# A change to a kernel

A Trainium2 kernel in raw Bass. Each change is traced through the code before it is run; then its result is given, and at the end why.

## The kernel

This version passes the check below. Parts that the changes do not touch are left out, as marked.

~~~python
from contextlib import ExitStack
import concourse.bass as bass
import numpy as np
from concourse import mybir
F32 = mybir.dt.float32
I32 = mybir.dt.int32
BF16 = mybir.dt.bfloat16
ALU = mybir.AluOpType
ACT = mybir.ActivationFunctionType
AX = mybir.AxisListType
EXP_LN = "natural_log_exp_and_others"
P = 128
H = 128
S = 512
CH = S // P
NB = 8
NT = NB * CH
NVH, NKH, DK = 16, 8, 64
NG = 4
C64 = 64
NCHUNK = S // C64
NM = NB * NCHUNK
HALF = S // 2
NP = NVH // 2
E = 8
# ... lines 26 to 28 left out
DI, DS, DTR = 256, 16, 8
DB = DI // P
FF = 512
SCORE_BIG = 1e30
# ... lines 33 to 37 left out
    def __init__(self, sem, names, rounds=None):
        self.sem, self.names, self.n, self.first = sem, names, 0, None
# ... lines 40 to 44 left out
    def at(self, rnd, name):
        if self.first is None:
            return self.sem, rnd * len(self.names) + self.names.index(name) + 1
        begin, names = self.first[rnd]
        return self.sem, begin + names.index(name) + 1
    def give(self, rnd, name):
        self.n += 1
        assert self.at(rnd, name)[1] == self.n, (name, rnd, self.n)
        return self.sem
class Loads:
    def __init__(self, sem):
        self.sem, self.n = sem, 0
    def up(self):
        self.n += 16
        return self.sem, 16
    def now(self):
        return self.sem, self.n
class Ctx:
# ... lines 63 to 65 left out
    def sb(self, name, shape, dtype=F32):
        return self.stack.enter_context(self.nc.sbuf_tensor(name, shape, dtype))
    def sem(self, name):
# ... lines 69 to 71 left out
    def loads(self, name):
        return Loads(self.sem(name))
# ... lines 74 to 82 left out
        for sem, value in signals:
# ... lines 84 to 86 left out
def constants(C):
    nc, pool = C.nc, C.nc.gpsimd
    made = Loads(C.sem("const_made"))
    def wave():
        made.n += 1
        return made.sem
    for name, shape, value in (("ones", [P, P], 1.0), ("eps_ln", [P, 1], LN_EPS), ("eps_rms", [P, 1], DK * RMS_EPS), ("head_ones", [P, P], 0.0),
                               ("mask_wide", [P, P], 0.0), ("head_of", [P, NH1], HD ** -0.5)):
        C.w[name] = C.sb(name, shape)
        pool.memset(C.w[name][:, :], value).then_inc(wave(), 1)
    ones, head_ones, mask_wide, head_of = (C.w[n] for n in ("ones", "head_ones", "mask_wide", "head_of"))
    before = C.w["before"] = C.sb("before", [P, E, E])
# ... lines 99 to 105 left out
    for name, op, base, mult, step in (("ident", ALU.is_equal, 0, 1, -1), ("mask_strict", ALU.is_ge, -1, -1, 1)):
        C.w[name] = C.sb(name, [P, P])
        pool.affine_select(out=C.w[name][:, :], in_=ones[:, :], compare_op=op, fill=0.0, base=base,
                           pattern=[[step, P]], channel_multiplier=mult).then_inc(wave(), 1)
    ident = C.w["ident"]
# ... lines 111 to 117 left out
    pool.affine_select(out=mask_wide[:, :], in_=mask_wide[:, :], compare_op=ALU.is_ge, fill=-SCORE_BIG, base=0,
                       pattern=[[-1, P]], channel_multiplier=1).then_inc(wave(), 1)
    pool.affine_select(out=head_of[:, :], in_=head_of[:, :], compare_op=ALU.is_ge, fill=0.0, base=0,
                       pattern=[[-HD, NH1]], channel_multiplier=1).then_inc(wave(), 1)
    pool.wait_ge(*made.now())
    for name, src in (("ident16", ident), ("mask_neg", mask_wide)):
        C.w[name] = C.sb(name, [P, P], BF16)
        pool.tensor_copy(C.w[name][:, :], src[:, :]).then_inc(wave(), 1)
    pool.affine_select(out=head_of[:, :], in_=head_of[:, :], compare_op=ALU.is_ge, fill=0.0, base=HD - 1,
                       pattern=[[HD, NH1]], channel_multiplier=-1).then_inc(wave(), 1)
    pick3 = C.w["pick3"] = C.sb("pick3", [3 * 2 * DS, 2 * DS], BF16)
    pool.tensor_tensor(pick3[:, :], ident[0:96, 0:32], ident[0:96, 32:64], ALU.add).then_inc(wave(), 1)
    pool.wait_ge(*made.now())
    pool.tensor_tensor(pick3[:, :], pick3[:, :], ident[0:96, 64:96], ALU.add).then_inc(wave(), 1)
    return made
def delta_constants(C, made):
    pool, w = C.nc.gpsimd, C.w
    ident = w["ident"]
    def wave():
        made.n += 1
# ... lines 138 to 143 stand in the diff
    wide_o, wide_a = C.sb("wide_o", [P, P]), C.sb("wide_a", [P, P])
    pick = w["pick"] = C.sb("pick", [96, NVH, C64], BF16)
    minus = w["minus"] = C.sb("minus", [96, 2, NP, C64], BF16)
# ... lines 147 to 160 stand in the diff
                       pattern=[[1, P]], channel_multiplier=-1).then_inc(wave(), 1)
    pool.memset(reset[:, :].rearrange("p (c t) -> p c t", t=C64)[:, :, 0:1], 0.0).then_inc(wave(), 1)
    pool.wait_ge(*made.now())
# ... lines 164 to 176 stand in the diff
    for u in range(2):
        pool.tensor_scalar(minus[:, u, :, :], id32[0:96, u:NVH:2].unsqueeze(2).to_broadcast([96, NP, C64]), -1.0, None, ALU.mult).then_inc(wave(), 1)
def load_weights(C, ins, loads, names_shapes):
    for name, shape in names_shapes:
        C.w[name] = C.sb(name, shape)
        C.nc.sync.dma_start(C.w[name][tuple(slice(None) for _ in shape)], ins[name]).then_inc(*loads.up())
    return loads.now()
class Gates:
    PE = ["tr", "a", "b", "cols"]
    ACT = ["ln", "rs", "xn", "a", "b", "ea", "la", "eb", "lb", "beta", "eg", "kf", "cols"]
    DVE = (sum([[f"s{c}", f"v{c}"] for c in range(CH)], []) + [f"n{c}" for c in range(CH)]
           + ["aabs", "babs", "asp", "ag", "bmin", "lnb", "scan", "kf", "gb"])
    POOL = sum([[f"{x}hi", f"{x}r1", f"{x}r2", f"{x}m1", f"{x}m2", f"{x}rr", f"{x}lo"] for x in ("g", "b")], [])
    def __init__(self, C, dram):
        sb = C.sb
        self.x = [sb(f"g_x{i}", [P, CH, H]) for i in range(2)]
        self.xn_tok = sb("g_xn_tok", [P, CH, H])
        self.xn = [sb(f"g_xn{i}", [P, 3 + S]) for i in range(2)]
# ... lines 195 to 202 stand in the diff
        self.stored = C.loads("g_stored")
        self.zeroed = C.loads("g_zeroed")
        self.pe = C.steps("g_matmuls", self.PE)
        self.act = C.steps("g_activations", self.ACT)
        self.dve = C.steps("g_vectors", self.DVE)
        self.pool = C.steps("g_splits", self.POOL)
class Channels:
    PE = [f"x{i}" for i in range(16)] + [f"z{i}" for i in range(4)]
    ACT = [f"z{i}" for i in range(4)] + ["k", "q", "v0", "v1", "sz0", "sz1"]
# ... lines 212 to 248 stand in the diff
    def __init__(self, C, banks):
        sb = C.sb
        self.bank = banks
        self.eg = [sb(f"st_eg{i}", [P, NP, C64]) for i in range(3)]
        self.kg = [sb(f"st_kg{i}", [P, NP, C64]) for i in range(2)]
        self.qd = [sb(f"st_qd{i}", [P, NP, C64]) for i in range(2)]
        self.xp = sb("st_xp", [P, NP, C64])
        self.err = sb("st_err", [P, NP, C64])
# ... lines 257 to 260 left out
        last = NCHUNK - 1
# ... lines 262 to 265 left out
        self.zeroed = C.steps("st_zeroed", ["s"])
# ... lines 267 to 278 left out
        self.gates, self.half, self.solved, self.chained, self.blocks = -1, -1, [-1, -1], -1, -1
# ... lines 280 to 285 left out
def quarter(q):
    return slice(32 * q, 32 * q + 32)
def half(u):
    return slice(64 * u, 64 * u + 64)
BLOCKS = [NG + g for g in range(NG)] + list(range(NG)) + list(range(2 * NG, 4 * NG))
def project_pe(C, G, X, V, T, go):
    pe, w = C.nc.tensor, C.w
    ident = w["ident"]
# ... lines 294 to 299 left out
    for hf in range(2 * NB):
# ... lines 301 to 304 left out
        if hf % 2 == 0:
# ... lines 306 to 320 left out
            cols = bank[:, 0:NCHUNK * 3 * NP].rearrange("p (c k a) -> p c k a", c=NCHUNK, k=3)
            pe.wait_ge(*G.act.at(b, "kf"))
            for c in range(NCHUNK):
                tok = slice(c * C64, (c + 1) * C64)
                for u in range(2):
                    plus, minus = w["id32"][0:NVH, u:NVH:2], w["nid32"][0:NVH, u:NVH:2]
# ... lines 327 to 347 left out
        go.half = hf
        yield
def project_act(C, G, X, V, T, go):
    act, w = C.nc.scalar, C.w
    for hf in range(2 * NB):
# ... lines 353 to 355 left out
        if hf % 2 == 0:
# ... lines 357 to 397 left out
            if b >= 2:
                act.wait_ge(*V.dve.at(NCHUNK * (b - 1) - 1, "xp"))
                act.wait_ge(*V.pool.at(NCHUNK * (b - 1) - 2, "scd"))
                for t in T:
                    act.wait_ge(*t.dve.at(NCHUNK * (b - 1) // 2 - 1, "kd"))
            act.activation(G.cols[b % 2][:, :, :, :].rearrange("p c k a -> p (c k a)"), bank[:, 0:NCHUNK * 3 * NP],
                           ACT.Copy).then_inc(G.act.give(b, "cols"), 1)
# ... lines 405 to 410 left out
        for n in range(4):
# ... lines 412 to 414 left out
                act.wait_ge(*V.dve.at(4 * hf - 5, "h"))
            act.activation(X.sz[i][:, 2 * n:2 * n + 2, :].rearrange("p a t -> p (a t)"), bank[:, :], ACT.Copy).then_inc(X.act.give(hf, f"z{n}"), 1)
            if n % 2:
# ... lines 418 to 424 stand in the diff
        go.half = hf
        yield
def project_dve(C, G, X, V, T, go):
    dve, w = C.nc.vector, C.w
    for hf in range(2 * NB):
# ... lines 430 to 432 left out
        if hf % 2 == 0:
            x = G.x[b % 2]
            def sig(name):
                return G.dve.give(b, name)
            def was(name):
                return G.dve.at(b, name)
            dve.wait_ge(G.x_in[b % 2].sem, 16 * (b // 2 + 1))
# ... lines 440 to 465 left out
            dve.tensor_tensor(G.b[:, :], G.b[:, :], G.tb[:, :], ALU.subtract).then_inc(sig("lnb"), 1)
# ... lines 467 to 473 left out
            dve.tensor_tensor(G.ta[0:NVH, :].rearrange("p (c t) -> p c t", t=C64), g[:, :, C64 - 1:C64].to_broadcast([NVH, NCHUNK, C64]), g,
                              ALU.subtract).then_inc(sig("kf"), 1)
# ... lines 476 to 478 left out
            go.take()
            go.gates = b
            yield
# ... lines 482 to 496 stand in the diff
                dve.scalar_tensor_tensor(out=dst, in0=bank[:, j:j + HALF], scalar=cw[:, block, j:j + 1], in1=dst,
                                         op0=ALU.mult, op1=ALU.add).then_inc(X.dve.give(hf, f"c{n}{j}"), 1)
            if n % 2:
# ... lines 500 to 504 left out
        go.half = hf
        yield
def project_pool(C, G, X, V, T, go):
    pool = C.nc.gpsimd
# ... lines 509 to 520 stand in the diff
            yield
        if hf % 2 == 0:
            go.take()
# ... lines 524 to 529 left out
            def sig(name):
                return G.pool.give(b, name)
            def was(name):
                return G.pool.at(b, name)
            for x, src, dst, made in (("g", G.g, G.g3[b % 2], "kf"), ("b", G.b, G.b3[b % 2], "gb")):
                pool.wait_ge(*G.dve.at(b, made))
                if x == "g":
                    pool.wait_ge(*G.act.at(b, "eg"))
                    pool.wait_ge(*G.dve.at(b, "gb"))
# ... lines 539 to 558 stand in the diff
            go.gates = b
            yield
        for n in range(20):
# ... lines 562 to 564 left out
        go.half = hf
        yield
def project_sp(C, G, X, V, T, go, ins):
    sp = C.nc.sync
    for hf in range(2 * NB):
# ... lines 570 to 572 left out
        if hf % 2 == 0:
            for n in ((0, 1) if b == 0 else (b + 1,)):
                if n < NB:
                    if n >= 2:
                        sp.wait_ge(*G.dve.at(n - 2, f"n{CH - 1}"))
                    sp.dma_start(G.x[n % 2][:, :, :], ins["x"][n].rearrange("(c p) h -> p c h", p=P)).then_inc(*G.x_in[n % 2].up())
# ... lines 579 to 583 left out
            sp.dma_start(G.dram[b], G.eg[:, :]).then_inc(*G.stored.up())
# ... lines 585 to 590 left out
        go.half = hf
        yield
def chunk_of(m):
    b, c = m // NCHUNK, m % NCHUNK
    return b, c, (m // 4) % 2, (c % 4) * C64, c * C64
# ... lines 596 to 724 stand in the diff
    act = C.nc.scalar
    bx, by = T.bank
    for r in range(NM // 2):
# ... lines 728 to 764 stand in the diff
    dve = C.nc.vector
    bx, by = T.bank
    for r in range(NM // 2):
        m = 2 * r + T.n
        b, c, i, t0, s0 = chunk_of(m)
        while go.half < m // 4 or go.chained < m - 3:
            yield
        d = D[m % 3]
        def by_key(a):
# ... lines 774 to 806 stand in the diff
def solve_pool(C, G, X, V, D, T, go):
    pool, w = C.nc.gpsimd, C.w
    for r in range(NM // 2):
        m = 2 * r + T.n
# ... lines 811 to 822 stand in the diff
def state_pe(C, G, X, V, D, T, O, go):
    pe, w = C.nc.tensor, C.w
    bp, bq = V.bank
    for m in range(NM):
        b, c, i, t0, s0 = chunk_of(m)
# ... lines 828 to 833 left out
        else:
            pe.wait_ge(*V.zeroed.at(0, "s"))
        if m % 4 == 0:
            pe.wait_ge(*X.act.at(m // 4, "v1"))
        pe.wait_ge(*V.pool.at(m, "kg"))
        for p in range(NP):
            out = slice(p * C64, (p + 1) * C64)
            for u in range(2):
                pe.matmul(bp[half(u), out], v[half(u), p, t0:t0 + C64], w["nid64"][half(u), :], start=True, stop=False, skip_group_check=True)
            for u in range(2):
                x = pe.matmul(bp[half(u), out], V.kg[m % 2][half(u), p, :], s[half(u), p, :], start=False, stop=True, skip_group_check=True)
# ... lines 845 to 858 stand in the diff
        pe.wait_ge(*t.dve.at(r, "kd"))
        if c < NCHUNK - 1:
            for p in range(NP):
                for u in range(2):
                    x = pe.matmul(bp[half(u), p * C64:(p + 1) * C64], d.kdec[half(u), p, :], V.err[half(u), p, :], start=True, stop=True)
            x.then_inc(V.pe.give(m, "su"), 1)
        pe.wait_ge(*V.pool.at(m, "qd"))
# ... lines 866 to 885 left out
def state_dve(C, G, X, V, O, go):
    dve = C.nc.vector
    bp, bq = V.bank
# ... lines 889 to 891 left out
    for m in range(NM):
        b, c, i, t0, s0 = chunk_of(m)
        while not solved_through(go, m):
            yield
        cols = G.cols[b % 2]
        dve.wait_ge(*V.pe.at(m, "x"))
        dve.tensor_tensor(V.xp[:, :, :], pairs(bp), cols[:, c, 0, :].unsqueeze(2).to_broadcast([P, NP, C64]), ALU.mult).then_inc(V.dve.give(m, "xp"), 1)
# ... lines 899 to 917 left out
def state_pool(C, G, X, V, go):
    pool = C.nc.gpsimd
    for m in range(NM):
        b, c, i, t0, s0 = chunk_of(m)
        while not solved_through(go, m):
            yield
        def by_key(a):
            return a[:, :, :].rearrange("p (g j) t -> p g j t", j=2)
# ... lines 926 to 934 left out
        pool.tensor_tensor(by_key(V.qd[m % 2]), of_key(X.q[i]), by_key(eg), ALU.mult).then_inc(V.pool.give(m, "qd"), 1)
# ... lines 936 to 992 left out
        bank = into(O.dve.at(n, "s0"))
# ... lines 994 to 1029 left out
        bank = go.banks[go.take()]
        dve.wait_ge(*O.pe.at(n, "o"))
        dve.tensor_copy(C.s0[:, n, :], bank[:, 0:P]).then_inc(O.dve.give(n, "s0"), 1)
        go.blocks = n
        yield
def output_pool(C, V, O, go):
    pool = C.nc.gpsimd
    for n in range(NM // 2):
# ... lines 1038 to 1048 left out
        def scale(i):
# ... lines 1050 to 1065 left out
def layer0_delta(C, ins, gate_dram, made):
# ... lines 1067 to 1073 left out
    G, X, V, O = Gates(C, gate_dram), Channels(C), State(C, C.bank[4:6]), Output(C)
    T = [Solve(C, n, C.bank[2 * n:2 * n + 2]) for n in range(2)]
    D = [Solved(C, i) for i in range(3)]
# ... lines 1077 to 1079 left out
    nc.scalar.activation(w["neg_exp_a"][:, :], w["a_log3"][:, :], ACT.Exp).then_inc(prep.give(0, "exp"), 1)
    nc.vector.wait_ge(*loaded)
    nc.vector.wait_ge(*made.now())
# ... lines 1083 to 1087 left out
    nc.tensor.wait_ge(*made.now())
    nc.tensor.wait_ge(*prep.at(0, "out"))
    nc.gpsimd.wait_ge(*made.now())
# ... lines 1091 to 1094 left out
    in_turn([state_pool(C, G, X, V, go), *(solve_pool(C, G, X, V, D, t, go) for t in T), project_pool(C, G, X, V, T, go), output_pool(C, V, O, go)])
    go = Emitted(shared)
    in_turn([state_pe(C, G, X, V, D, T, O, go), *(solve_pe(C, G, X, D, t, go) for t in T), project_pe(C, G, X, V, T, go), output_pe(C, V, O, go)])
    go = Emitted(shared)
    in_turn([state_act(C, V, go), *(solve_act(C, G, X, V, D, t, go) for t in T), project_act(C, G, X, V, T, go), output_act(C, V, O, go)])
# ... lines 1100 to 1112 stand in the diff
def output_marks(go):
    for n in range(NM // 2):
        while go.chained < 2 * n + 1:
            yield
        for _ in range(4):
# ... lines 1118 to 1120 left out
class Mixture:
    PE = ["tr", "rt", "wtr", "db"]
    ACT = ["ln1", "rs1", "ln2", "rs2", "nx", "ex", "wt", "silu"]
    LN = lambda t: sum([[f"{t}s{c}", f"{t}a{c}"] for c in range(CH)], [])
    DVE = (LN("x") + [f"xn{c}" for c in range(CH)] + LN("y") + [f"yn{c}" for c in range(CH)] + ["lg"]
# ... lines 1126 to 1128 left out
        def sb(name, shape):
            return C.sb(f"m{n}_{name}", shape)
        self.bank = bank
# ... lines 1132 to 1141 left out
        self.pick = sb("pick", [P, CH, E])
        self.weight = sb("weight", [P, CH, E])
        self.red = sb("red", [P, CH])
        self.wt = sb("wt", [E, S])
# ... lines 1146 to 1157 left out
        self.bank, self.experts = banks, EXPERTS[n]
# ... lines 1159 to 1179 left out
    def sig(x):
        return prep.give(0, f"{name}_{x}")
    def was(x):
        return prep.at(0, f"{name}_{x}")
# ... lines 1184 to 1210 left out
    bank = M.bank
# ... lines 1212 to 1226 left out
        for _ in range(CH + 3):
# ... lines 1228 to 1259 left out
        for _ in range(CH + 1):
# ... lines 1261 to 1273 left out
def mixture_dve(C, M, X, n, go):
    dve, w = C.nc.vector, C.w
    for r, b in enumerate(range(n, NB, 2)):
        x = C.x_tok[:, b * CH:(b + 1) * CH, :]
        def sig(name):
            return M.dve.give(r, name)
        def was(name):
            return M.dve.at(r, name)
        for src, dst, t, rs in ((x, M.xn_tok, "x", "rs1"), (M.xn_tok, M.nx_tok, "y", "rs2")):
# ... lines 1283 to 1300 left out
        for c in range(CH):
            others = M.logit[:, c, :].unsqueeze(1).to_broadcast([P, E, E])
            rows = slice(c * E, (c + 1) * E)
# ... lines 1304 to 1306 left out
            dve.tensor_tensor(M.eq[:, rows, :], M.eq[:, rows, :], w["before"][:, :, :], ALU.mult).then_inc(sig(f"eb{c}"), 1)
# ... lines 1308 to 1323 left out
        dve.tensor_tensor(M.weight[:, :, :], M.weight[:, :, :], M.pick[:, :, :], ALU.mult).then_inc(sig("pick"), 1)
# ... lines 1325 to 1346 left out
        for _ in range(4 + CH + 3):
# ... lines 1348 to 1420 left out
        bank = X.bank[uses % 3]
# ... lines 1422 to 1435 left out
def expert_act(C, M, X, go):
    act, w = C.nc.scalar, C.w
    uses = 0
    for r, (b, e) in enumerate([(b, e) for b in range(NB) for e in X.experts]):
# ... lines 1440 to 1468 left out
        if kind == 0:
# ... lines 1470 to 1474 left out
            for m in range(FB):
                act.wait_ge(*X.dve.at(r, f"n{m}"))
                act.activation(X.h2[:, m, :], X.h2[:, m, :], ACT.Gelu, bias=w["ln0_b"][:, s, m:m + 1],
                               scale=w["ln0_g"][:, s, m:m + 1]).then_inc(X.act.give(r, f"g{m}"), 1)
# ... lines 1479 to 1526 left out
        bank = X.bank[uses % 3]
# ... lines 1528 to 1573 left out
    for name, shape in (("up_w", [P, E, F]), ("spec0_w", [P, 2, FB, F]), ("spec1a_w", [P, 2, FB, F // 2]), ("spec1b_w", [P, 2, FB // 2, F]),
                        ("down_w", [P, E, FB, H]), ("spec2_w", [P, 2, FB, F])):
        loaded[name] = load_weights(C, ins, C.loads(f"{name}_load"), [(name, shape)])
    M = [Mixture(C, n, C.bank[6 + n]) for n in range(2)]
    X = [ExpertLine(C, n, C.bank[3 * n:3 * n + 3]) for n in range(2)]
# ... lines 1579 to 1608 left out
def layer1_weights(C, ins):
    nc, w = C.nc, C.w
    loads = C.loads("weights1")
# ... lines 1612 to 1653 left out
        bank = C.bank[b % 2]
# ... lines 1655 to 1674 left out
def norms1_dve(C, R, N):
    dve, w = C.nc.vector, C.w
    for b in range(NB):
        rows = slice(b * CH, (b + 1) * CH)
        for src, dst, t, rs in ((C.x_tok[:, rows, :], R.xn1[:, rows, :], "x", "rs1"), (R.xn1[:, rows, :], N.n_tok, "y", "rs2")):
# ... lines 1680 to 1698 left out
        sb = C.sb
# ... lines 1700 to 1717 left out
        self.act = [C.steps(f"at_exps{a}", ["p0", "pt0", "p1", "p2", "pt2", "p3"]) for a in range(4)]
# ... lines 1719 to 1726 left out
def attention_pe(C, A, Z, T, go):
# ... lines 1728 to 1748 left out
    for b in range(NB):
        for i in range(CH):
            r, nk = b * CH + i, (i + 1) * P
            q_head, k, v = A.q_head[r % 2], A.k[b % 2], A.v[b % 2]
            for g in range(4):
                for stage in range(5):
                    for a in range(4):
                        h, sc = 4 * g + a, C.bank[a]
                        if stage == 0:
# ... lines 1758 to 1768 left out
                            pe.matmul(sc[:, i * P:nk], w["ident16"][:, :], w["mask_neg"][:, :], start=False, stop=True,
                                      skip_group_check=True).then_inc(A.pe[a].give(r, f"s{g}"), 1)
# ... lines 1771 to 1942 left out
    for n, _ in enumerate(line):
# ... lines 1944 to 1948 left out
        sb = C.sb
# ... lines 1950 to 1958 left out
        self.da = [sb(f"ss_da{i}", [P, S]) for i in range(4)]
        self.h = [sb(f"ss_h{i}", [P, S]) for i in range(4)]
        self.y = sb("ss_y", [P, DB, S])
        self.zeroed = C.loads("ss_zeroed")
# ... lines 1963 to 2020 left out
def state_space_act(C, A, Z, T, go):
    act, w = C.nc.scalar, C.w
    b5, b6 = C.bank[5], C.bank[6]
    for b in range(NB):
# ... lines 2025 to 2056 left out
        def decays(n):
            for m in range(DB):
# ... lines 2059 to 2061 left out
                act.activation(Z.da[(2 * n + m) % 4][:, :], Z.dt[:, m, :], ACT.Exp,
                               scale=w["neg_a1"][:, m, n:n + 1]).then_inc(Z.act.give(b, f"a{n}_{m}"), 1)
# ... lines 2064 to 2077 left out
        def sig(name):
            return Z.dve.give(b, name)
        def was(name):
            return Z.dve.at(b, name)
# ... lines 2082 to 2098 left out
        dve.tensor_copy(Z.bc3[:, :], Z.bc[:, :]).then_inc(sig("hi"), 1)
# ... lines 2100 to 2152 left out
    for buf in Z.raw:
# ... lines 2154 to 2158 left out
        for _ in range(2 * DB + 2 + DB):
# ... lines 2160 to 2185 left out
    pe, w, bank = C.nc.tensor, C.w, C.bank[7]
# ... lines 2187 to 2230 left out
    act, w, bank = C.nc.scalar, C.w, C.bank[7]
# ... lines 2232 to 2253 left out
    dve, w, bank = C.nc.vector, C.w, C.bank[7]
# ... lines 2255 to 2258 left out
        rows = slice(b * CH, (b + 1) * CH)
# ... lines 2260 to 2293 left out
        sb = C.sb
# ... lines 2295 to 2300 left out
        self.low = sb("sl_low", [P, 1])
        self.high = sb("sl_high", [P, 1])
# ... lines 2303 to 2314 left out
        self.last = C.steps("sl_last", ["rest"] + [f"ex{x}" for x in range(E)] + ["pos"] + [f"at{x}" for x in range(E)] + ["mine", "slot", "done"])
        self.last_pe = C.steps("sl_last_matmuls", ["all", "strict"])
def selection_pe(C, G, go):
    pe, w, bank = C.nc.tensor, C.w, C.bank[7]
# ... lines 2319 to 2332 left out
        cols = G.kinds[:, :, :].rearrange("p n t -> p (n t)")
# ... lines 2334 to 2340 left out
    cols = G.picks[:, :, :].rearrange("p n t -> p (n t)")
# ... lines 2342 to 2353 left out
    dve, w, bank = C.nc.vector, C.w, C.bank[7]
# ... lines 2355 to 2362 left out
    dve.tensor_reduce(G.low[:, :], G.range[:, :], AX.X, ALU.max).then_inc(first.give(0, "low"), 1)
# ... lines 2364 to 2371 left out
        def sig(name):
            return G.dve.give(x, name)
        def was(name):
            return G.dve.at(x, name)
# ... lines 2376 to 2378 left out
        dve.tensor_tensor(G.masked[:, :], scores[:, x, :], G.avail[:, :], ALU.mult).then_inc(sig("mask"), 1)
# ... lines 2380 to 2404 left out
        dve.tensor_tensor(G.high[:, :], G.low[:, :], G.step[:, ROUNDS - 1:ROUNDS], ALU.add).then_inc(sig("high"), 1)
# ... lines 2406 to 2426 left out
        dve.tensor_tensor(G.picks[:, x, :], G.rank[:, 0, :], G.rank[:, 1, :], ALU.add).then_inc(sig("pick"), 1)
# ... lines 2428 to 2430 left out
    last = G.last
# ... lines 2432 to 2451 left out
    N, A, Z, T, G = Norms1(C), Attention(C), StateSpace(C), Tail(C), Selection(C)
# ... lines 2453 to 2475 left out
        self.bank, self.n = banks, n
# ... lines 2477 to 2502 left out
        b0, b1, b2, b3 = X.bank
# ... lines 2504 to 2527 left out
        b0, b1, b2, b3 = X.bank
# ... lines 2529 to 2570 left out
    loads = C.loads("weights2")
# ... lines 2572 to 2576 left out
    X = [Expert1(C, n, C.bank[4 * n:4 * n + 4]) for n in range(2)]
# ... lines 2578 to 2611 left out
        C = Ctx(nc, whole)
        psum = whole.enter_context(nc.psum_tensor("psum", [P, 8, 512], F32))
        C.bank = [psum[:, i, :] for i in range(8)]
        made = constants(C)
# ... lines 2616 to 2618 left out
        C.s0 = C.sb("s0", [P, NT, H])
        with ExitStack() as C.stack:
            layer0_delta(C, ins, gate_dram, made)
        C.stack = whole
        C.x_tok = C.sb("x_tok", [P, NT, H])
# ... lines 2624 to 2681 left out
    xp = f["x_proj_w"].reshape(DB, P, DTR + 2 * DS).transpose(1, 0, 2)
# ... lines 2683 to 2708 left out
~~~

## The check

Each version is built for the chip and then run in the instruction-level simulator with its race detector on. The run must end, and the outputs must be finite and agree with the reference within bounds. A version can fail by a data race, a semaphore race, a deadlock, NaN or inf, wrong values, a read of memory that it has not written, or a refusal by the build. The simulator fills memory that was never written with NaN and refuses most reads of bytes that still belong to an earlier tile. The race detector takes semaphore waits and drains, with what follows from them, as order. Queue order serves between TensorE's matmuls and transposes, except in the row-tile case below; on another engine it does not order a compute instruction's write after an earlier compute instruction's read, whatever the distance. It also counts as data races, when nothing orders them, two engines on one PSUM bank and 32-partition quadrant, reads included; two matmuls from different row tiles of one tiling mode into one bank and quadrant; and two Pool instructions in which different Q7 cores both read or both write the same 16 partitions, the cores being counted from each operand's start partition. A wait on an engine's compute instruction covers its earlier compute instructions. Most reads of SBUF or PSUM bytes last written under another tensor's name are refused, padding included.

## Change 1, to the kernel above

~~~diff
--- before.py
+++ after.py
@@ -138,6 +138,7 @@
         return made.sem
     id32 = w["id32"] = C.sb("id32", [P, 32])
     nid32 = w["nid32"] = C.sb("nid32", [P, 32])
+    id64 = w["id64"] = C.sb("id64", [P, DK])
     nid64 = w["nid64"] = C.sb("nid64", [P, DK])
     mask_o = w["mask_o"] = C.sb("mask_o", [P, C64], BF16)
     mask_a = w["mask_a"] = C.sb("mask_a", [P, C64], BF16)
@@ -147,14 +148,13 @@
     reset = w["reset"] = C.sb("reset", [96, S])
     pool.wait_ge(*made.now())
     pool.tensor_tensor(id32[:, :], ident[:, 0:32], ident[:, 32:64], ALU.add).then_inc(wave(), 1)
-    pool.tensor_tensor(nid64[:, :], ident[:, 0:64], ident[:, 64:128], ALU.add).then_inc(wave(), 1)
+    pool.tensor_tensor(id64[:, :], ident[:, 0:64], ident[:, 64:128], ALU.add).then_inc(wave(), 1)
     pool.memset(wide_o[:, :], 0.0).then_inc(wave(), 1)
     pool.memset(wide_a[:, :], 0.0).then_inc(wave(), 1)
-    pool.memset(mask_a[:, :], 0.0).then_inc(wave(), 1)
     pool.memset(reset[:, :], 1.0).then_inc(wave(), 1)
     pool.wait_ge(*made.now())
     pool.tensor_tensor(id32[:, :], id32[:, :], ident[:, 64:96], ALU.add).then_inc(wave(), 1)
-    pool.tensor_scalar(nid64[:, :], nid64[:, :], -1.0, None, ALU.mult).then_inc(wave(), 1)
+    pool.tensor_scalar(nid64[:, :], id64[:, :], -1.0, None, ALU.mult).then_inc(wave(), 1)
     pool.affine_select(out=wide_o[:, :], in_=wide_o[:, :], compare_op=ALU.is_ge, fill=-SCORE_BIG, base=0,
                        pattern=[[1, P]], channel_multiplier=-1).then_inc(wave(), 1)
     pool.affine_select(out=wide_a[:, :], in_=wide_a[:, :], compare_op=ALU.is_ge, fill=-SCORE_BIG, base=-1,
@@ -164,13 +164,8 @@
     pool.tensor_tensor(id32[:, :], id32[:, :], ident[:, 96:128], ALU.add).then_inc(wave(), 1)
     pool.wait_ge(*made.now())
     for u in range(2):
-        pool.tensor_copy(mask_o[64 * u:64 * u + 64, :], wide_o[64 * u:64 * u + 64, 64 * u:64 * u + 64]).then_inc(wave(), 1)
-        pool.wait_ge(*made.now())
-    for q in range(4):
-        pool.tensor_copy(mask_a[32 * q:32 * q + 32, 0:32], wide_a[32 * q:32 * q + 32, 32 * q:32 * q + 32]).then_inc(wave(), 1)
-        pool.wait_ge(*made.now())
-    for q in (1, 3):
-        pool.memset(mask_a[32 * q:32 * q + 32, 32:64], -SCORE_BIG).then_inc(wave(), 1)
+        for mask, wide in ((mask_o, wide_o), (mask_a, wide_a)):
+            pool.tensor_copy(mask[64 * u:64 * u + 64, :], wide[64 * u:64 * u + 64, 64 * u:64 * u + 64]).then_inc(wave(), 1)
         pool.wait_ge(*made.now())
     pool.tensor_scalar(nid32[:, :], id32[:, :], -1.0, None, ALU.mult).then_inc(wave(), 1)
     pool.tensor_copy(pick[:, :, :], id32[0:96, 0:NVH].unsqueeze(2).to_broadcast([96, NVH, C64])).then_inc(wave(), 1)
@@ -195,8 +190,8 @@
         self.stats, self.mv, self.rstd = sb("g_stats", [P, CH, 6]), sb("g_mv", [P, CH, 2]), sb("g_rstd", [P, CH])
         self.a, self.b, self.ta, self.tb, self.g = (sb(f"g_{n}", [96, S]) for n in ("a", "b", "ta", "tb", "g"))
         self.beta, self.eg, self.kf = (sb(f"g_{n}", [NVH, S]) for n in ("beta", "eg", "kf"))
-        self.g3 = [sb(f"g_g3{i}", [96, S + 32], BF16) for i in range(2)]
-        self.b3 = [sb(f"g_b3{i}", [96, S + 32], BF16) for i in range(2)]
+        self.g3 = [sb(f"g_g3{i}", [96, S], BF16) for i in range(2)]
+        self.b3 = [sb(f"g_b3{i}", [96, S], BF16) for i in range(2)]
         self.cols = [sb(f"g_cols{i}", [P, NCHUNK, 3, NP]) for i in range(2)]
         self.dram = dram
         self.x_in = [C.loads(f"g_x_in{i}") for i in range(2)]
@@ -212,37 +207,33 @@
     DVE = [f"c{i}{j}" for i in range(16) for j in (3, 2, 1, 0)]
     def __init__(self, C):
         sb = C.sb
-        self.k = [sb(f"ch_k{i}", [P, NG, HALF + 32]) for i in range(2)]
+        self.k = [sb(f"ch_k{i}", [P, NG, HALF]) for i in range(2)]
         self.q = [sb(f"ch_q{i}", [P, NG, HALF]) for i in range(2)]
         self.v = [sb(f"ch_v{i}", [P, NP, HALF]) for i in range(2)]
         self.sz = [sb(f"ch_z{i}", [P, NP, HALF]) for i in range(2)]
-        self.zeroed = C.loads("ch_zeroed")
         self.pe = C.steps("ch_matmuls", self.PE)
         self.act = C.steps("ch_activations", self.ACT)
         self.dve = C.steps("ch_convolved", self.DVE)
 class Solve:
-    PE = ["ea", "eo", "kq", "p0", "ab0", "ab1", "z1", "ab2", "z2", "p4", "z3", "z4", "t11", "wt", "zc"]
-    ACT = ["da", "do", "p0", "ab0", "ab1", "ab2", "p4", "t11", "wt", "zc"]
-    DVE = ["a", "at", "kd", "z1", "z2", "z3", "z4"]
+    PE = ["ea", "eo", "kq", "kt", "low1", "up2", "low2", "z1", "up4", "low4", "z2", "up8", "low8", "z3", "up16", "low16", "z4", "low32", "z5"]
+    ACT = ["da", "do", "low1", "up2", "low2", "up4", "low4", "up8", "low8", "up16", "low16", "low32"]
+    DVE = ["up", "at", "kd", "z1", "z2", "z3", "z4", "z5"]
     POOL = ["z0"]
     def __init__(self, C, n, banks):
-        def sb(name, shape):
-            return C.sb(f"s{n}_{name}", shape)
+        def sb(name):
+            return C.sb(f"s{n}_{name}", [P, NP, C64])
         self.n, self.bank = n, banks
-        self.da = sb("da", [P, NP, C64])
-        self.do = sb("do", [P, NP, C64])
-        self.a = sb("a", [P, NP, C64])
-        self.pw = sb("pw", [P, NP, 32])
-        self.t11 = sb("t11", [P, NP, 32])
-        self.wt = sb("wt", [P, NP, 32])
+        self.da = self.up2 = sb("da")
+        self.do = self.low2 = sb("do")
+        self.up = sb("up")
+        self.low = sb("low")
         self.pe = C.steps(f"s{n}_matmuls", self.PE)
         self.act = C.steps(f"s{n}_activations", self.ACT)
         self.dve = C.steps(f"s{n}_vectors", self.DVE)
         self.pool = C.steps(f"s{n}_pool", self.POOL)
 class Solved:
     def __init__(self, C, i):
-        self.z = C.sb(f"sd_z{i}", [P, NP, 32])
-        self.zc = C.sb(f"sd_zc{i}", [P, NP, 32])
+        self.z = C.sb(f"sd_z{i}", [P, NP, C64])
         self.at = C.sb(f"sd_at{i}", [P, NP, C64])
         self.kdec = C.sb(f"sd_kdec{i}", [P, NP, C64])
 class State:
@@ -418,7 +409,7 @@
                 yield
         act.wait_ge(*X.dve.at(hf, "c150"))
         act.wait_ge(*X.act.at(hf, "z3"))
-        for name, view in (("k", X.k[i][:, :, 0:HALF]), ("q", X.q[i][:, :, :]), ("v0", X.v[i][:, 0:4, :]), ("v1", X.v[i][:, 4:8, :]),
+        for name, view in (("k", X.k[i][:, :, :]), ("q", X.q[i][:, :, :]), ("v0", X.v[i][:, 0:4, :]), ("v1", X.v[i][:, 4:8, :]),
                            ("sz0", X.sz[i][:, 0:4, :]), ("sz1", X.sz[i][:, 4:8, :])):
             act.activation(view, view, ACT.Silu).then_inc(X.act.give(hf, name), 1)
         act.preload_act_table_set(EXP_LN)
@@ -482,15 +473,13 @@
         cw = w["conv0"]
         for n, block in enumerate(BLOCKS):
             bank = go.banks[go.take()]
-            dst = (X.k[i][:, n, 0:HALF] if n < NG else X.q[i][:, n - NG, :]) if n < 2 * NG else X.v[i][:, n - 2 * NG, :]
+            dst = (X.k[i][:, n, :] if n < NG else X.q[i][:, n - NG, :]) if n < 2 * NG else X.v[i][:, n - 2 * NG, :]
             dve.wait_ge(*X.pe.at(hf, f"x{n}"))
             if n == 0 and hf >= 2:
                 dve.wait_ge(*V.pe.at(4 * hf - 5, "x"))
                 dve.wait_ge(*V.pool.at(4 * hf - 5, "qd"))
                 for t in T:
-                    dve.wait_ge(*t.pe.at((4 * hf - 5) // 2, "p0"))
-            elif n == 0 and hf == 0:
-                dve.wait_ge(*X.zeroed.now())
+                    dve.wait_ge(*t.pe.at((4 * hf - 5) // 2, "kt"))
             dve.tensor_scalar(dst, bank[:, 3:3 + HALF], cw[:, block, 3:4], None, ALU.mult).then_inc(X.dve.give(hf, f"c{n}3"), 1)
             for j in (2, 1, 0):
                 dve.wait_ge(*X.dve.at(hf, f"c{n}{j + 1}"))
@@ -509,12 +498,6 @@
     for buf in G.xn:
         G.zeroed.n += 1
         pool.memset(buf[:, 0:3], 0.0).then_inc(G.zeroed.sem, 1)
-    for buf in G.g3 + G.b3:
-        G.zeroed.n += 1
-        pool.memset(buf[:, S:S + 32], 0.0).then_inc(G.zeroed.sem, 1)
-    for buf in X.k:
-        X.zeroed.n += 1
-        pool.memset(buf[:, :, HALF:HALF + 32], 0.0).then_inc(X.zeroed.sem, 1)
     for hf in range(2 * NB):
         b = hf // 2
         while go.chained < 4 * hf - 5:
@@ -539,20 +522,20 @@
                     if b >= 2:
                         for t in T:
                             pool.wait_ge(*t.pe.at(NCHUNK * (b - 1) // 2 - 1, "eo"))
-                pool.tensor_copy(dst[:, 0:S], src[:, :]).then_inc(sig(x + "hi"), 1)
+                pool.tensor_copy(dst[:, :], src[:, :]).then_inc(sig(x + "hi"), 1)
                 pool.wait_ge(*was(x + "hi"))
                 for k in (1, 2):
                     rows = quarter(k)
-                    pool.tensor_tensor(src[rows, :], src[rows, :], dst[rows, 0:S], ALU.subtract).then_inc(sig(f"{x}r{k}"), 1)
+                    pool.tensor_tensor(src[rows, :], src[rows, :], dst[rows, :], ALU.subtract).then_inc(sig(f"{x}r{k}"), 1)
                 for k in (1, 2):
                     rows = quarter(k)
                     pool.wait_ge(*was(f"{x}r{k}"))
-                    pool.tensor_copy(dst[rows, 0:S], src[rows, :]).then_inc(sig(f"{x}m{k}"), 1)
+                    pool.tensor_copy(dst[rows, :], src[rows, :]).then_inc(sig(f"{x}m{k}"), 1)
                 rows = quarter(2)
                 pool.wait_ge(*was(x + "m2"))
-                pool.tensor_tensor(src[rows, :], src[rows, :], dst[rows, 0:S], ALU.subtract).then_inc(sig(x + "rr"), 1)
+                pool.tensor_tensor(src[rows, :], src[rows, :], dst[rows, :], ALU.subtract).then_inc(sig(x + "rr"), 1)
                 pool.wait_ge(*was(x + "rr"))
-                pool.tensor_copy(dst[rows, 0:S], src[rows, :]).then_inc(sig(x + "lo"), 1)
+                pool.tensor_copy(dst[rows, :], src[rows, :]).then_inc(sig(x + "lo"), 1)
                 pool.wait_ge(*was(x + "lo"))
             yield
             go.take()
@@ -596,129 +579,95 @@
 def solve_pe(C, G, X, D, T, go):
     pe, w = C.nc.tensor, C.w
     bx, by = T.bank
-    id32, nid32, ident = w["id32"], w["nid32"], w["ident"]
+    ident = w["ident"]
     for r in range(NM // 2):
         m = 2 * r + T.n
         b, c, i, t0, s0 = chunk_of(m)
         while go.half < m // 4 or go.chained < m - 3:
             yield
-        g3, b3, k, q_chan, d = G.g3[b % 2], G.b3[b % 2], X.k[i], X.q[i], D[m % 3]
+        g3, b3, k, q_chan, z = G.g3[b % 2], G.b3[b % 2], X.k[i], X.q[i], D[m % 3].z
         def was(engine, name):
             pe.wait_ge(*engine.at(r, name))
-        def level(out, weights, src, last):
+        def exponents(bank, mask, rows, name):
+            pe.matmul(bank[:, :], w["ident16"][:, :], w[mask][:, :].unsqueeze(1).to_broadcast([P, NP, C64]), start=True, stop=False,
+                      skip_group_check=True)
             for p in range(NP):
-                for q in range(4):
-                    t = pe.matmul(out(q, p), weights(q, p), src(q, p), start=True, stop=True)
-            if last is not None:
-                t.then_inc(T.pe.give(r, last), 1)
-        if r == 0:
-            pe.wait_ge(*G.zeroed.now())
+                pe.matmul(bank[:, p * C64:(p + 1) * C64], w["pick"][:, 2 * p:2 * p + 2, :].rearrange("p u t -> p (u t)"), rows[:, s0:s0 + C64],
+                          start=False, stop=False, skip_group_check=True)
+            for u in range(2):
+                t = pe.matmul(bank[half(u), :], g3[:, s0:s0 + C64], w["minus"][:, u, :, :].rearrange("p a t -> p (a t)"), start=False,
+                              stop=True, skip_group_check=True)
+            t.then_inc(T.pe.give(r, name), 1)
+        def product(bank, left, right, name):
+            for p in range(NP):
+                for u in range(2):
+                    t = pe.matmul(bank[half(u), p * C64:(p + 1) * C64], left[half(u), p, :], right[half(u), p, :], start=True, stop=True)
+            t.then_inc(T.pe.give(r, name), 1)
         if m % NCHUNK < 2:
             pe.wait_ge(*G.pool.at(b, "blo"))
         if r:
-            pe.wait_ge(*T.act.at(r - 1, "wt"))
-        for bank, mask in ((bx, "mask_a"), (by, "mask_o")):
-            if bank is by and r:
-                pe.wait_ge(*T.act.at(r - 1, "zc"))
-            pe.matmul(bank[:, :], w["ident16"][:, :], w[mask][:, :].unsqueeze(1).to_broadcast([P, NP, C64]), start=True, stop=False,
-                      skip_group_check=True)
-            for p in range(NP):
-                cols = slice(p * C64, (p + 1) * C64)
-                if bank is bx:
-                    for q in range(4):
-                        pe.matmul(bank[quarter(q), cols], w["pick"][:, 2 * p + q // 2, 0:32], b3[:, s0 + 32 * (q % 2):s0 + 32 * (q % 2) + C64],
-                                  start=False, stop=False, skip_group_check=True)
-                else:
-                    pe.matmul(bank[:, cols], w["pick"][:, 2 * p:2 * p + 2, :].rearrange("p u t -> p (u t)"), g3[:, s0:s0 + C64],
-                              start=False, stop=False, skip_group_check=True)
-            for u in range(2):
-                t = pe.matmul(bank[half(u), :], g3[:, s0:s0 + C64], w["minus"][:, u, :, :].rearrange("p a t -> p (a t)"), start=False,
-                              stop=True, skip_group_check=True)
-            t.then_inc(T.pe.give(r, "ea" if bank is bx else "eo"), 1)
+            pe.wait_ge(*T.dve.at(r - 1, "z5"))
+        exponents(bx, "mask_a", b3, "ea")
+        if r:
+            pe.wait_ge(*T.act.at(r - 1, "low32"))
+        exponents(by, "mask_o", g3, "eo")
         yield
         if m % 4 < 2:
             pe.wait_ge(*X.act.at(m // 4, "q"))
         was(T.act, "da")
         for g in range(NG):
-            for q in range(4):
-                rows = half(q // 2)
-                pe.matmul(bx[quarter(q), g * C64:(g + 1) * C64], k[rows, g, t0 + 32 * (q % 2):t0 + 32 * (q % 2) + 32],
-                          k[rows, g, t0 + 32 * (q % 2):t0 + 32 * (q % 2) + C64], start=True, stop=True)
-            for u in range(2):
-                t = pe.matmul(bx[half(u), (NG + g) * C64:(NG + g + 1) * C64], k[half(u), g, t0:t0 + C64], q_chan[half(u), g, t0:t0 + C64],
-                              start=True, stop=True)
+            for n, right in enumerate((k, q_chan)):
+                for u in range(2):
+                    t = pe.matmul(bx[half(u), (n * NG + g) * C64:(n * NG + g + 1) * C64], k[half(u), g, t0:t0 + C64], right[half(u), g, t0:t0 + C64],
+                                  start=True, stop=True)
         t.then_inc(T.pe.give(r, "kq"), 1)
-        yield
         was(T.act, "do")
         for g in range(NG):
             for u in range(2):
-                pe.matmul(by[half(u), 256 + g * C64:256 + (g + 1) * C64], k[half(u), g, t0:t0 + C64], ident[half(u), half(u)], start=True, stop=True)
-        was(T.dve, "a")
-        def cols(p):
-            return slice(p * 32, p * 32 + 32)
-        def diag(q, p):
-            return T.a[quarter(q), p, 0:32]
-        level(lambda q, p: by[quarter(q), cols(p)], diag, lambda q, p: id32[quarter(q), :], "p0")
-        yield
-        ab = [T.da, T.do]
-        def pw(q, p):
-            return T.pw[quarter(q), p, :]
-        def low(n):
-            return lambda q, p: ab[n % 2][quarter(q), p, 0:32]
-        def high(n):
-            return lambda q, p: ab[n % 2][quarter(q), p, 32:64]
-        def x_low(q, p):
-            return bx[quarter(q), p * C64:p * C64 + 32]
-        def x_high(q, p):
-            return bx[quarter(q), p * C64 + 32:p * C64 + 64]
-        def y_high(q, p):
-            return by[quarter(q), 256 + p * 32:256 + p * 32 + 32]
-        def z(q, p):
-            return d.z[quarter(q), p, :]
-        was(T.act, "p0")
+                t = pe.matmul(by[half(u), g * C64:(g + 1) * C64], k[half(u), g, t0:t0 + C64], ident[half(u), half(u)], start=True, stop=True)
+        t.then_inc(T.pe.give(r, "kt"), 1)
+        yield
         was(T.dve, "at")
-        level(x_low, pw, diag, None)
-        level(x_high, diag, pw, "ab0")
-        yield
-        was(T.act, "ab0")
-        level(x_low, high(0), low(0), None)
-        level(x_high, low(0), high(0), "ab1")
-        was(T.pool, "z0")
-        was(T.dve, "kd")
-        level(y_high, high(0), z, "z1")
-        yield
-        was(T.act, "ab1")
-        level(x_low, high(1), low(1), None)
-        level(x_high, low(1), high(1), "ab2")
-        was(T.dve, "z1")
-        level(y_high, high(1), z, "z2")
-        yield
-        was(T.act, "ab2")
-        level(lambda q, p: bx[quarter(q), cols(p)], low(2), high(2), "p4")
-        was(T.dve, "z2")
-        level(y_high, high(2), z, "z3")
-        yield
-        was(T.act, "p4")
-        was(T.dve, "z3")
-        level(y_high, pw, z, "z4")
-        yield
-        was(T.dve, "z4")
-        level(lambda q, p: bx[quarter(q), cols(p)], z, lambda q, p: id32[quarter(q), :], "t11")
-        yield
-        was(T.act, "t11")
         for p in range(NP):
             for u in range(2):
-                t = pe.matmul(bx[quarter(2 * u + 1), 256 + p * 32:256 + p * 32 + 32], T.a[quarter(2 * u), p, 32:64], T.t11[quarter(2 * u), p, :],
-                              start=True, stop=True)
-        t.then_inc(T.pe.give(r, "wt"), 1)
-        yield
-        was(T.act, "wt")
-        for p in range(NP):
-            for u in range(2):
-                low_rows = quarter(2 * u + 1)
-                pe.matmul(by[quarter(2 * u), cols(p)], T.wt[low_rows, p, :], d.z[low_rows, p, :], start=True, stop=True)
-                t = pe.matmul(by[low_rows, cols(p)], nid32[low_rows, :], d.z[low_rows, p, :], start=True, stop=True)
-        t.then_inc(T.pe.give(r, "zc"), 1)
+                t = pe.matmul(bx[half(u), p * C64:(p + 1) * C64], T.up[half(u), p, :], ident[half(u), half(u)], start=True, stop=True)
+        t.then_inc(T.pe.give(r, "low1"), 1)
+        yield
+        was(T.dve, "kd")
+        was(T.act, "low1")
+        product(by, T.low, T.up, "up2")
+        product(bx, T.up, T.low, "low2")
+        yield
+        was(T.act, "up2")
+        was(T.act, "low2")
+        was(T.pool, "z0")
+        product(by, T.low2, z, "z1")
+        product(bx, T.low2, T.up2, "up4")
+        was(T.dve, "z1")
+        product(by, T.up2, T.low2, "low4")
+        yield
+        was(T.act, "up4")
+        was(T.act, "low4")
+        product(bx, T.low, z, "z2")
+        product(by, T.low, T.up, "up8")
+        was(T.dve, "z2")
+        product(bx, T.up, T.low, "low8")
+        yield
+        was(T.act, "up8")
+        was(T.act, "low8")
+        product(by, T.low2, z, "z3")
+        product(bx, T.low2, T.up2, "up16")
+        was(T.dve, "z3")
+        product(by, T.up2, T.low2, "low16")
+        yield
+        was(T.act, "up16")
+        was(T.act, "low16")
+        product(bx, T.low, z, "z4")
+        product(by, T.up, T.low, "low32")
+        yield
+        was(T.act, "low32")
+        was(T.dve, "z4")
+        product(bx, T.low2, z, "z5")
         go.solved[T.n] = r
         yield
 def solve_act(C, G, X, V, D, T, go):
@@ -728,37 +677,37 @@
         m = 2 * r + T.n
         while go.half < m // 4 or go.chained < m - 3:
             yield
-        d = D[m % 3]
-        def copy(dst, src, after, name, func=ACT.Copy, scale=1.0):
-            act.wait_ge(*T.pe.at(r, after))
-            act.activation(dst, src, func, scale=scale).then_inc(T.act.give(r, name), 1)
-        def flat(a):
-            return a[:, :, :].rearrange("p a t -> p (a t)")
-        copy(flat(T.da), bx[:, :], "ea", "da", ACT.Exp)
-        copy(flat(T.do), by[:, :], "eo", "do", ACT.Exp)
-        yield
-        yield
-        copy(flat(T.pw), by[:, 0:256], "p0", "p0")
-        yield
-        act.wait_ge(*T.dve.at(r, "a"))
-        copy(flat(T.da), bx[:, :], "ab0", "ab0")
-        yield
+        def copy(dst, bank, name):
+            act.wait_ge(*T.pe.at(r, name))
+            act.activation(dst[:, :, :].rearrange("p a t -> p (a t)"), bank[:, :], ACT.Copy).then_inc(T.act.give(r, name), 1)
+        if r:
+            act.wait_ge(*T.pe.at(r - 1, "low16"))
+        act.wait_ge(*T.pe.at(r, "ea"))
+        act.activation(T.da[:, :, :].rearrange("p a t -> p (a t)"), bx[:, :], ACT.Exp).then_inc(T.act.give(r, "da"), 1)
+        if r:
+            act.wait_ge(*T.pe.at(r - 1, "z5"))
+        act.wait_ge(*T.pe.at(r, "eo"))
+        act.activation(T.do[:, :, :].rearrange("p a t -> p (a t)"), by[:, :], ACT.Exp).then_inc(T.act.give(r, "do"), 1)
+        yield
+        yield
+        copy(T.low, bx, "low1")
+        yield
+        copy(T.up2, by, "up2")
         act.wait_ge(*T.dve.at(r, "at"))
-        copy(flat(T.do), bx[:, :], "ab1", "ab1")
-        yield
-        act.wait_ge(*T.pe.at(r, "z1"))
-        copy(flat(T.da), bx[:, :], "ab2", "ab2")
-        yield
-        copy(flat(T.pw), bx[:, 0:256], "p4", "p4")
-        yield
-        yield
-        copy(flat(T.t11), bx[:, 0:256], "t11", "t11")
-        yield
-        copy(flat(T.wt), bx[:, 256:512], "wt", "wt")
-        yield
-        if m >= 3:
-            act.wait_ge(*V.pe.at(m - 3, "tx"))
-        copy(flat(d.zc), by[:, 0:256], "zc", "zc", scale=-1.0)
+        copy(T.low2, bx, "low2")
+        yield
+        act.wait_ge(*T.pool.at(r, "z0"))
+        copy(T.up, bx, "up4")
+        copy(T.low, by, "low4")
+        yield
+        copy(T.up2, by, "up8")
+        copy(T.low2, bx, "low8")
+        yield
+        copy(T.up, bx, "up16")
+        copy(T.low, by, "low16")
+        yield
+        copy(T.low2, by, "low32")
+        yield
         go.solved[T.n] = r
         yield
 def solve_dve(C, G, X, V, D, T, go):
@@ -774,33 +723,41 @@
             return a[:, :, :].rearrange("p (g j) t -> p g j t", j=2)
         def keys(x):
             return x.rearrange("p (g j t) -> p g j t", j=1, t=C64).to_broadcast([P, NG, 2, C64])
+        def add(bank, name):
+            dve.wait_ge(*T.pe.at(r, name))
+            dve.tensor_tensor(d.z[:, :, :], bank[:, :].rearrange("p (a t) -> p a t", a=NP), d.z[:, :, :], ALU.add).then_inc(T.dve.give(r, name), 1)
         yield
         dve.wait_ge(*T.pe.at(r, "kq"))
         dve.wait_ge(*T.act.at(r, "da"))
         if r:
-            dve.wait_ge(*T.pe.at(r - 1, "wt"))
-        dve.tensor_tensor(by_key(T.a), keys(bx[:, 0:256]), by_key(T.da), ALU.mult).then_inc(T.dve.give(r, "a"), 1)
+            dve.wait_ge(*T.pe.at(r - 1, "low32"))
+        dve.tensor_tensor(by_key(T.up), keys(bx[:, 0:256]), by_key(T.da), ALU.mult).then_inc(T.dve.give(r, "up"), 1)
         dve.wait_ge(*T.act.at(r, "do"))
         if m >= 3:
             dve.wait_ge(*V.pe.at(m - 3, "o"))
         dve.tensor_tensor(by_key(d.at), keys(bx[:, 256:512]), by_key(T.do), ALU.mult).then_inc(T.dve.give(r, "at"), 1)
-        yield
-        dve.wait_ge(*T.act.at(r, "p0"))
+        dve.wait_ge(*T.pe.at(r, "kt"))
         if c < 2:
             dve.wait_ge(*G.act.at(b, "cols"))
         kf = G.cols[b % 2][:, c, 1, :].rearrange("p (g j) -> p g j", j=2).unsqueeze(3).to_broadcast([P, NG, 2, DK])
-        dve.tensor_tensor(by_key(d.kdec), keys(by[:, 256:512]), kf, ALU.mult).then_inc(T.dve.give(r, "kd"), 1)
-        yield
-        yield
-        for n in (1, 2, 3, 4):
-            dve.wait_ge(*T.pe.at(r, f"z{n}"))
-            if n == 1:
-                dve.wait_ge(*T.pool.at(r, "z0"))
-            else:
-                dve.wait_ge(*T.dve.at(r, f"z{n - 1}"))
-            dve.tensor_tensor(d.z[:, :, :], by[:, 256:512].rearrange("p (a t) -> p a t", a=NP), d.z[:, :, :], ALU.add).then_inc(T.dve.give(r, f"z{n}"), 1)
-            yield
-        yield
+        dve.tensor_tensor(by_key(d.kdec), keys(by[:, 0:256]), kf, ALU.mult).then_inc(T.dve.give(r, "kd"), 1)
+        yield
+        yield
+        yield
+        dve.wait_ge(*T.pool.at(r, "z0"))
+        add(by, "z1")
+        yield
+        dve.wait_ge(*T.dve.at(r, "z1"))
+        add(bx, "z2")
+        yield
+        dve.wait_ge(*T.dve.at(r, "z2"))
+        add(by, "z3")
+        yield
+        dve.wait_ge(*T.dve.at(r, "z3"))
+        add(bx, "z4")
+        yield
+        dve.wait_ge(*T.dve.at(r, "z4"))
+        add(bx, "z5")
         yield
         go.solved[T.n] = r
         yield
@@ -811,12 +768,12 @@
         while go.half < m // 4 or go.chained < m - 3:
             yield
         yield
-        pool.wait_ge(*T.dve.at(r, "a"))
+        pool.wait_ge(*T.dve.at(r, "up"))
         if m >= 3:
             pool.wait_ge(*V.pe.at(m - 3, "tx"))
-        pool.tensor_tensor(D[m % 3].z[:, :, :], w["id32"][:, :].unsqueeze(1).to_broadcast([P, NP, 32]), T.a[:, :, 0:32],
+        pool.tensor_tensor(D[m % 3].z[:, :, :], w["id64"][:, :].unsqueeze(1).to_broadcast([P, NP, C64]), T.up[:, :, :],
                            ALU.subtract).then_inc(T.pool.give(r, "z0"), 1)
-        for _ in range(9):
+        for _ in range(8):
             yield
         go.solved[T.n] = r
         yield
@@ -845,14 +802,12 @@
         x.then_inc(V.pe.give(m, "x"), 1)
         yield
         pe.wait_ge(*V.dve.at(m, "xp"))
-        pe.wait_ge(*t.act.at(r, "zc"))
+        pe.wait_ge(*t.dve.at(r, "z5"))
         if m:
             pe.wait_ge(*V.dve.at(m - 1, "h"))
         for p in range(NP):
-            out = slice(p * C64, (p + 1) * C64)
             for u in range(2):
-                pe.matmul(bq[quarter(2 * u), out], d.z[quarter(2 * u), p, :], V.xp[quarter(2 * u), p, :], start=True, stop=True)
-                x = pe.matmul(bq[quarter(2 * u + 1), out], d.zc[half(u), p, :], V.xp[half(u), p, :], start=True, stop=True)
+                x = pe.matmul(bq[half(u), p * C64:(p + 1) * C64], d.z[half(u), p, :], V.xp[half(u), p, :], start=True, stop=True)
         x.then_inc(V.pe.give(m, "tx"), 1)
         yield
         pe.wait_ge(*V.act.at(m, "err"))
@@ -1100,13 +1055,13 @@
     go = Emitted(shared)
     in_turn([state_dve(C, G, X, V, O, go), *(solve_dve(C, G, X, V, D, t, go) for t in T), project_dve(C, G, X, V, T, go), output_dve(C, V, O, go)])
     fence(C, O.dve.at(NM // 2 - 1, "s0"), O.pool.at(NM // 2 - 1, "hn1"), O.act.at(NM // 2 - 1, "rs1"), V.dve.at(NM - 1, "h"),
-          V.pool.at(NM - 1, "qd"), V.act.at(NM - 1, "err"), *(t.act.at(NM // 2 - 1, "zc") for t in T))
+          V.pool.at(NM - 1, "qd"), V.act.at(NM - 1, "err"), *(t.dve.at(NM // 2 - 1, "z5") for t in T))
 def solved_marks(T, go):
     for r in range(NM // 2):
         m = 2 * r + T.n
         while go.half < m // 4 or go.chained < m - 3:
             yield
-        for _ in range(10):
+        for _ in range(8):
             yield
         go.solved[T.n] = r
         yield
~~~

### Trace

1. Hunks in order.
 - `delta_constants`: adds `id64`; `nid64` comes from it; `mask_a` loses its memset and quarter copies.
 - `Gates`/`Channels`: `g3`, `b3`, `k` lose 32 pad columns; `X.zeroed` goes.
 - `Solve`/`Solved`: new step lists. `da` doubles as `up2`, `do` as `low2`; `up`, `low` are new; `z` becomes [P,8,64]; `zc`, `pw`, `t11`, `wt` go.
 - `project_act`, `project_dve`, `project_pool`: views; the wait on `p0` becomes `kt`; pad memsets go.
 - `solve_pe/act/dve/pool`: full 64-wide doubling on `bx`, `by`.
 - `state_pe`: waits on dve `z5`, multiplies with one `z`.
 - Fence and `solved_marks`: `z5`, 8 yields.

2. Constants. Is `id64` complete before `nid64` reads it? The add signals, then `pool.wait_ge(*made.now())` stands before `tensor_scalar(nid64, id64, -1.0)`. The masks: u=0 writes rows 0-63 and u=1 rows 64-127, all 64 columns of both, so the dropped memset leaves nothing unwritten. The two copies of one u touch different tensors, and a wait follows them.

3. Shapes. The largest `s0` is 448, so `g3[:, s0:s0+64]` ends at 512. The largest `t0` is 192, so `k` ends at 256. No printed read of the padding remains. Does dropping the r=0 wait on `G.zeroed` expose `xn`? That wait stood in `solve_pe`, after the half-0 projection was emitted, so it did not protect those reads.

4. Algebra. `wide_a` keeps col-row-1>=0, strictly upper. `up[i,t]` = k_i·k_t·exp(b_t-g_i), and `low1` = up.T @ I. `product(by, low, up)` is low.T@up = up². Then `z1` = up²z, `z2` = up⁴z, `z3` = up⁸z, `z4` = up¹⁶z. `low32` = up16.T@low16, giving `z5` = up³²z. From z0 = I-up the product is (I+up)⁻¹ exactly, because up⁶⁴=0. `state_pe` takes z.T @ xp, the lower inverse. The signs agree with the old block solve.

5. Bank `bx` in PE order.
 - `ea(r)` waits dve `z5(r-1)`; the last ACT read, `up16`, was awaited before `z4`.
 - `kq` waits `da`. `low1` waits `at`, the later of the two DVE reads. `low2` waits act `low1`. `up4` waits act `low2`.
 - `z2` waits act `up4`; `low8` waits dve `z2`; `up16` waits act `low8`; `z4` waits act `up16`; `z5` waits dve `z4`.
 Every reader is awaited.

6. Bank `by`.
 - `eo` waits act `low32(r-1)`. `kt` waits `do`. `up2` waits `kd`.
 - `z1` waits act `up2`; `low4` waits dve `z1`; `up8` waits act `low4`.
 - `z3` waits act `up8`; `low16` waits dve `z3`; `low32` waits act `low16`.
 ACT and DVE never meet in one bank: ACT `low4` follows PE `low4`, which follows DVE `z1`, and the later pairs are alike. Among the 64-row matmuls, row tile 64u always writes partitions of half u, so these row tiles do not share a quadrant. `start=True` clears bits, not data, as the Trainium skill's PSUM page says, and each product column is a single matmul.

7. SBUF reuse.
 - `da(r)` overwrites `up2`, last read by `up16` and `low16`: ACT waits `low16(r-1)`.
 - `do(r)` overwrites `low2`, last read by `z5`: it waits `z5(r-1)`.
 - ACT `up2` destroys `da`; PE `up2` waited `kd`, after DVE `up`. ACT `low2` destroys `do` and waits `at`.
 - ACT `up4` destroys `up` and waits Pool `z0`. DVE `up(r)` waits `low32(r-1)`, the last reader. ACT `low1(r)` waits PE `low1(r)`, behind `z4(r-1)` and `low32(r-1)`.
 - `D[m%3].z` is rewritten after `tx(m-3)`. DVE writes `z1` after PE `z1` has read z; each further add waits for the previous one.

8. Projection reuse at hf=2: `(4*2-5)//2` = 1, so the `kt` waits cover chunks 2 and 3, and for hf=15 r=27 covers 54 and 55. `kt` follows `kq`, the other reader of `k` in `solve_pe` and its reader of `q`. `g3`/`b3` rewriting waits `eo`, after `ea`.

9. Does the emission stay in step? Yields before `go.solved`: PE has eo, kt, low1, low2, low4, low8, low16, low32 = 8. ACT has 8. DVE has 1+3+4 = 8. `solved_marks` has 8. Pool has one before `z0` plus `range(8)` = 9. The old Pool had 1+9 = 10, like its peers. Pool therefore emits `state_pool(m)` one turn late.

10. Can this close a cycle? It needs PE with `x(m)` before `kq(m')` while Pool has `z0(m')` before `kg(m)`. First trip: both lines start at turn 0. PE marks them at 8; at 9 it emits `x(0)`, and `kq(2)` at 10. Pool marks at 9; at 10 it emits `kg(0)`, since state stands first in `in_turn`, and `z0(2)` at 11. The order is the same, because Pool's next solve starts late too.

11. Middle trip, assuming three turns per state chunk: PE starts T0 at 9, 18, 27 and T1 at 11, 20, 29; Pool starts T0 at 10, 20, 30 and T1 at 12, 22, 32. `x(3)` at 21 follows `kq(4)` at 19; `kg(3)` at 23 follows `z0(4)` at 21. The orders agree again. At m=8 the start also depends on `go.half`, whose yields are partly left out. If that gate holds PE's m=8 until after `x(7)`, while Pool is not held as much, the orders would flip and the queues would lock. The deciding yields are in left-out lines, so the last trips cannot be settled either.

12. Is PE's queue otherwise consistent inside a turn? PE `low4` waits DVE `z1` of the same turn, and DVE needs only PE `z1` and Pool `z0`, both earlier. ACT's `z5(r-1)` wait meets a PE instruction emitted a turn before.

13. Weighing: algebra, bank handovers and buffer aliasing all close. The riskiest new access is ACT `up4` over `T.up`, which Pool reads for `z0`; `act.wait_ge(*T.pool.at(r, "z0"))` closes it. The one open fault is Pool's extra yield, a possible deadlock that the printed trips do not reach. The forecast is a pass, with deadlock as the alternative.

Verdict before the run: it passes the check (chance of passing: 69 in 100).

### Result

The version deadlocked.

~~~text
DeadlockException: Deadlock detected!
simulate(): machine quiescent with 46 timeline(s) still parked — deadlock:
  core 0 I-167: parked on SemWait { wait: SyncWait { sync_type: semaphore, id: 108, ant_name: Some("g_activations"), wait_mode: sem_ge_imm, wait_value: Some(24), wait_reg: None }, receive_overhead_ns: 0 }
  core 0 I-29746: parked on SemWait { wait: SyncWait { sync_type: semaphore, id: 126, ant_name: Some("s0_matmuls"), wait_mode: sem_ge_imm, wait_value: Some(58), wait_reg: None }, receive_overhead_ns: 8 }
  core 0 I-32752: parked on SemWait { wait: SyncWait { sync_type: semaphore, id: 130, ant_name: Some("s1_matmuls"), wait_mode: sem_ge_imm, wait_value: Some(55), wait_reg: None }, receive_overhead_ns: 7 }
  core 0 I-3906: parked on SemWait { wait: SyncWait { sync_type: semaphore, id: 120, ant_name: Some("st_pool"), wait_mode: sem_ge_imm, wait_value: Some(13), wait_reg: None }, receive_overhead_ns: 29 }
[cut]
~~~

## Trying a fix

Step 9 found Pool's ninth yield but miscounted DVE, which also has nine: 1+3+4, plus the kept yield after `z5`. PE, ACT and `solved_marks` have eight. The waits, in a cut message: `s0_matmuls` 58 = 3*19+1 is `ea` of m=6; `s1_matmuls` 55 = 2*19+17 is `z4` of m=5; `g_activations` 24 = 13+11 is `eg` of b=1; `st_pool` 13 is likely PE's wait for `kg` of m=4. With three turns per state chunk, PE emits `x(4)` at turn 27, before that `z4` and `ea`; Pool emits `kg(4)` only at 30, likely behind a b=1 gate wait, and those gates need the stalled ACT and DVE. A repair must give every line eight; shortening the two late lines leaves the matched ones alone.

~~~diff
--- before.py
+++ after.py
@@ -759,5 +759,4 @@
         dve.wait_ge(*T.dve.at(r, "z4"))
         add(bx, "z5")
-        yield
         go.solved[T.n] = r
         yield
@@ -774,5 +773,5 @@
         pool.tensor_tensor(D[m % 3].z[:, :, :], w["id64"][:, :].unsqueeze(1).to_broadcast([P, NP, C64]), T.up[:, :, :],
                            ALU.subtract).then_inc(T.pool.give(r, "z0"), 1)
-        for _ in range(8):
+        for _ in range(7):
             yield
         go.solved[T.n] = r
~~~

All four engine lines and the marks now set `go.solved` on the eighth turn, so state, solve and gate work is emitted in the same order on every queue. `z0` stays at turn 1 and `z5` at turn 8, beside their PE partners. The edits touch no data, bank or count. What remains is the risk that left-out projection yields relied on the old ten-turn solve, or that the early stop hid a race or a numerical fault in later chunks. Chance of passing: 85 in 100.

The patched version passed the check.

The pass confirms that the stall is gone once Pool and DVE both set their solved mark on the eighth turn; the patched version was not run on a chip. The two hunks ran only together, so neither is proven needed or enough alone. The turn numbers assume three turns per state chunk, and the gate wait on Pool rests partly on left-out lines. It is a cure: the doubling stays whole, and no wait is added. The sentence that a repair must give every line eight was too strict: a common count is what keeps the lines in step, and before the change it was ten.

## Why change 1 failed

Each engine runs its queue in the order in which its generators emitted it. A solve line that takes more yields to its mark than its peers on the other engines moves the work that waits for that mark later in its own queue, and the queues lock if the waits then close a cycle. Before the change every solve line and `solved_marks` took ten.

The code decides the order, so a chip would hang too: the Trainium skill's debugging page names unsatisfiable semaphore waits as a cause, and its PSUM page makes the ScalarE, VectorE and GpSimdE queues strict FIFO and has TensorE's matmuls start in program order.

The trace in hindsight. Step 9's "DVE has 1+3+4 = 8" leaves out the context `yield` kept after `add(bx, "z5")`. Step 12's DVE `z1` "of the same turn" rests on that count and fails from the second round on, where DVE starts later than PE.

Steps 10 and 11 then tested only `x`/`kq` against `kg`/`z0`. They did not set the late `kg` against `project_pool`, which shares Pool's queue and starts on `while go.chained < 4 * hf - 5`. Its printed `eg` wait gives an edge from Pool to ACT, and ACT's `ea` wait gives one to PE. Step 11's own figures, PE at 9, 18, 27 against Pool at 10, 20, 30, show the slip growing by one per round.

Step 13 set the mismatch aside as an open alternative, although `solved_marks` with `range(8)` prints the count that the lines were meant to share. Its "one open fault" leaves out DVE's extra yield, and the stall did not lie beyond the trips: the decoded waits on the solve lines are for chunks 5 and 6, within the turns that step 11 lists and before the m=8 that it feared.

To carry over. When a change alters the stages of generators that several engines run in lockstep, recount every yield before each shared mark on every engine, context lines included. Test any mismatch against every other generator on the same queue.
